# Graph network layers with layer norms over batched node features

A Trainium2 kernel in raw Bass, and a series of changes to it. Each change is traced through the code, then its result is given.

The kernel records each engine's instructions in a `Queues` object: every `Q.op` returns a token, `number` turns the tokens that are waited on into semaphore counts, and `replay` emits the queues with those waits. The nonzero pattern of the adjacency matrix lies in SBUF as fp16 in `Bm`, and node features are split into a high and a low fp16 half, so one output tile is a sum of 32 matmuls over 16 node tiles in one PSUM bank, plus a conditional part queued by `low_pass`. `product` runs four tiles interleaved over the node tiles in banks 0 to 3 and then twelve tiles one at a time in the same banks. Between matmuls `Tasks` resumes up to two generators (`work1`, `work2`, `work3`), which read finished banks, transpose and multiply in banks 4 to 7 and apply the layer norm. `bfree[b]` holds the tokens of the last queued read of a bank, and `unread[b]` says that a task's read of the bank has not been queued yet.

## The inputs

The reference program's inputs, by name, type and shape:

~~~text
x: float32 [8, 2048, 64]
adj: float32 [2048, 2048]
L0_gnn_embedding: float32 [2048, 16]
L0_gnn_weight: float32 [16, 3, 64, 64]
L0_gnn_bias: float32 [16, 64]
L1_gnn_a: float32 [128, 1]
L2_gnn_W: float32 [64, 64]
L2_gnn_b: float32 [64]
L3_gnn_intervention_value: float32 [1, 64]
L3_gnn_W1: float32 [64, 128]
L3_gnn_b1: float32 [64]
L3_gnn_W2: float32 [64, 64]
L3_gnn_b2: float32 [64]
~~~

## The kernel

This version passes the check below. Parts that the changes do not touch are left out, as marked.

~~~python
import numpy as np
import concourse.bass as bass
from concourse import mybir
from contextlib import ExitStack
F32 = mybir.dt.float32
F16 = mybir.dt.float16
I32 = mybir.dt.int32
ALU = mybir.AluOpType
ACT = mybir.ActivationFunctionType
AX = mybir.AxisListType
NT = 16
B, C, D = 8, 64, 16
BC = B * C
N = 2048
PE, AC, DV, PO, SP = "tensor", "scalar", "vector", "gpsimd", "sync"
ENGINES = (PE, AC, DV, PO, SP)
class Tok:
    def __init__(self, section, sem=None, val=0):
        self.section, self.sem, self.val, self.used = section, sem, val, False
def tokens(waits):
    for w in waits:
        if isinstance(w, (list, tuple)):
            yield from tokens(w)
        elif w is not None:
            yield w
class Queues:
    def __init__(self, sems):
        self.q = {e: [] for e in ENGINES}
        self.sems = sems
        self.section = None
        self.dma = {}
    def op(self, eng, fn, *waits):
        tok = Tok(self.section)
        flat = list(tokens(waits))
        for w in flat:
            assert w.section is None or w.section == self.section, "a wait on what may not run"
            w.used = True
        self.q[eng].append((self.section, fn, flat, tok))
        return tok
    def load(self, eng, out, in_, sem, *waits):
        tok = Tok(self.section, sem, self.dma.get(id(sem), 0) + 16)
        self.dma[id(sem)] = tok.val
        self.op(eng, lambda e: (e.dma_start(out, in_).then_inc(sem, 16), None)[1], *waits)
        return tok
    def number(self):
        for eng in ENGINES:
            count = {}
            for section, _, _, tok in self.q[eng]:
                if tok.used and tok.sem is None:
                    count[section] = count.get(section, 0) + 1
                    tok.sem, tok.val = self.sems[eng, section], count[section]
    def replay(self, eng, e, flags):
        seen = {}
        items, k = self.q[eng], 0
        def emit(item, seen):
            _, fn, waits, tok = item
            need = {}
            for w in waits:
                if seen.get(id(w.sem), 0) < w.val:
                    need[id(w.sem)] = (w.sem, max(w.val, need.get(id(w.sem), (0, 0))[1]))
            for key, (sem, val) in need.items():
                e.wait_ge(sem, val)
                seen[key] = val
            ins = fn(e)
            if tok.used:
                ins.then_inc(tok.sem, 1)
        while k < len(items):
# ... lines 68 to 71 left out
            if section is None:
                for item in items[k:end]:
                    emit(item, seen)
            else:
                with e.If(flags[eng, section]()):
                    inner = dict(seen)
# ... lines 78 to 80 left out
def gnn_kernel(nc, x_in, at_in, a_in, embt_in, emb_in, w0_in, w0b_in, wl_in, w1t_in, w2t_in,
               w1_in, w2_in, b1_in, rows_in, out):
    ctx = ExitStack()
    with ctx:
        def sb(name, shape, dt):
            return ctx.enter_context(nc.sbuf_tensor(name, shape, dt))
        def sem(name):
            return ctx.enter_context(nc.semaphore(name))
        Bm = sb("Bm", [128, NT, N], F16)
        S0 = sb("S0", [128, NT, 1024], F16)
        S1 = sb("S1", [128, NT, 1024], F16)
        X = sb("X", [128, NT, BC], F32)
        R = sb("R", [128, 3, N], F32)
        W01 = sb("W01", [128, 2, 1024], F16)
        W2 = sb("W2", [128, 2, 1024], F16)
        T3 = sb("T3", [128, 3072], F32)
        M2 = sb("M2", [128, 2048], F32)
        bdh = sb("bdh", [128, 4, 128], F16)
        bdl = sb("bdl", [128, 4, 128], F16)
        i16 = sb("i16", [128, 128], F16)
        i32 = sb("i32", [128, 128], F32)
        ones = sb("ones", [128, 128], F32)
        emb = sb("emb", [128, NT, D], F32)
        rows = sb("rows", [128, 5, C], F32)
        b1c = sb("b1c", [128, 1], F32)
        b1s = sb("b1s", [128, 3], F32)
        b2s = sb("b2s", [128, 4, C], F32)
        nrm = sb("nrm", [128, 3, C], F32)
        st = sb("st", [128, 12], F32)
        sr = sb("sr", [128, 12], F32)
        fl = sb("fl", [128, 5], F32)
        fr = sb("fr", [128, 5], F32)
        fi = sb("fi", [128, 2], I32)
        cs = sb("cs", [128, 64], F32)
        ra = sb("ra", [128, 8, NT], F32)
        xm = sb("xm", [128, NT], F32)
        sm = sb("sm", [128, 2, 32], F32)
        PS = ctx.enter_context(nc.psum_tensor("PS", [128, 4096], F32))
        blo = nc.dram_tensor("blo", [NT, 128, NT, 128], F16, kind="Internal").ap()
        rmax, rmin, nr, sg1, sg0, deg, r2, cw = (ra[:, k, :] for k in range(8))
        def bank(b):
            return PS[:, b * 512:(b + 1) * 512]
        def bank16(b):
            return bank(b).bitcast(F16)
        def col(k):
            return cs[:, k:k + 1]
        def grid(ap, n=C):
            return ap.rearrange("p (b c) -> p b c", c=n)
        def spread(ap8):
            return ap8.unsqueeze(2).broadcast_to([128, B, C])
        def each_b(ap64):
            return ap64.unsqueeze(1).broadcast_to([128, B, C])
        sems = {(e, s): sem(f"s_{e}_{s}") for e in ENGINES for s in (None, "G", "H")}
        Q = Queues(sems)
# ... lines 135 to 141 left out
        s_out = [sem(f"s_out{k}") for k in range(2)]
        def pe(fn, *w): return Q.op(PE, fn, *w)
        def act(fn, *w): return Q.op(AC, fn, *w)
        def dve(fn, *w): return Q.op(DV, fn, *w)
        def pool(fn, *w): return Q.op(PO, fn, *w)
        def mm(o, l, r, start, stop, *w):
            return pe(lambda e: e.matmul(o, l, r, start=start, stop=stop), *w)
        def transpose(o, i, ident, *w):
            return pe(lambda e: e.transpose(o, i, ident), *w)
        def ts(o, i, s1, s2, o1, o2, *w, on=DV):
            return Q.op(on, lambda e: e.tensor_scalar(o, i, s1, s2, o1, o2) if o2 is not None
                        else e.tensor_scalar(o, i, s1, None, o1), *w)
        def tt(o, a, b, f, *w, on=DV):
            return Q.op(on, lambda e: e.tensor_tensor(o, a, b, f), *w)
        def stt(o, a, s, b, f, g, *w):
            return dve(lambda e: e.scalar_tensor_tensor(out=o, in0=a, scalar=s, in1=b, op0=f, op1=g), *w)
        def red(o, i, f, *w, absolute=False):
            return dve(lambda e: e.tensor_reduce(o, i, op=f, axis=AX.X, apply_absolute_value=absolute), *w)
        def fn(o, i, func, *w, **kw):
            return act(lambda e: e.activation(o, i, func, **kw), *w)
        def copy(on, o, i, *w):
            if on == AC:
                return fn(o, i, ACT.Copy, *w)
            return Q.op(on, lambda e: e.tensor_copy(o, i), *w)
        bfree = {b: [] for b in range(8)}
        unread = {b: False for b in range(8)}
        z0 = pool(lambda e: e.memset(i32[:, :], 0.0))
        z1 = pool(lambda e: e.memset(ones[:, :], 1.0))
        k_i32 = pool(lambda e: e.affine_select(out=i32[:, :], in_=i32[:, :], compare_op=ALU.not_equal, fill=1.0,
                                               base=0, pattern=[[-1, 128]], channel_multiplier=1), z0)
        k_i16 = pool(lambda e: e.tensor_copy(i16[:, :], i32[:, :]), k_i32)
        k_one = z1
        k_st = pool(lambda e: e.memset(st[:, :], 0.0))
        bds = M2[:, 1536:2048].rearrange("p (k m) -> p k m", k=4)
        z_bd = pool(lambda e: e.memset(bds, 0.0))
        Wa, Wb = T3[:, 0:1024], T3[:, 1024:2048]
        NB = T3[:, 2048:3072].rearrange("p (t c) -> p t c", c=C)
        embt = T3[0:D, 0:1536]
# ... lines 180 to 185 left out
        def load_small(o, i, *w):
            return Q.load(AC, o, i, next(small), *w)
        for jt in range(NT):
            x_ready.append(Q.load(AC, X[:, jt, :], xr[jt], s_x[jt % 4],
                                  x_ready[jt - 4] if jt >= 4 else None))
            if jt == 0:
                l_emb = load_small(emb[:, :, :], emb_in.rearrange("(t p) d -> p t d", p=128))
                l_et = load_small(embt, embt_in[:, 0:1536])
                l_et2 = load_small(embt2, embt_in[:, 1536:2048])
                l_rows = load_small(rows[:, :, :], rows_in.rearrange("p (k c) -> p k c", c=C))
                l_bias = load_small(nrm[0:D, 2, :], w0b_in)
                l_b1 = load_small(b1c[:, :], b1_in)
# ... lines 198 to 202 left out
        for t in range(NT):
            src = embt[:, t * 128:(t + 1) * 128] if t < 12 else embt2[:, (t - 12) * 128:(t - 11) * 128]
            k_nb = mm(PS[:, 3072 + t * C:3072 + (t + 1) * C], src, nrm[0:D, 2, :], True, True,
                      l_et, l_et2, l_bias)
# ... lines 207 to 211 left out
        SX = 64.0
        p0 = [None] * NT
        def xpart(S, jt):
            return S[:, jt, :].rearrange("p (b k c) -> p b k c", k=2, c=C)[:, :, 0, :]
        def tpart(S, jt):
            return S[:, jt, :].rearrange("p (b k c) -> p b k c", k=2, c=C)[:, :, 1, :]
        def split(jt, scale, *w):
            a = fn(xpart(S0, jt), grid(X[:, jt, :]), ACT.Copy, *w, scale=scale)
            return stt(xpart(S1, jt), grid(X[:, jt, :]), scale, xpart(S0, jt), ALU.mult, ALU.subtract, a, *w)
# ... lines 221 to 224 left out
        def ring(src):
            nonlocal nring
            k = nring % 3
            nring += 1
            return k, Q.load(SP, R[:, k, :], src, s_ring[k], ring_tok[k])
        last = {}
        def pair(b, it, jt, rh, rl, *w):
            mm(bank(b), Bm[:, jt, it * 128:(it + 1) * 128], rh(jt), jt == 0, False, *w)
            return mm(bank(b), Bm[:, jt, it * 128:(it + 1) * 128], rl(jt), False, jt == NT - 1)
        gload = {"n": 0, "tok": [None, None], "saved": None}
        def low_pass(tiles, banks, rh, *w):
            keep = Q.section
            Q.section = "G"
            for it, b in zip(tiles, banks):
                k = gload["n"] % 2
                gload["n"] += 1
                dst = R[:, 2, k * 1024:(k + 1) * 1024].bitcast(F16).rearrange("p (t i) -> p t i", i=128)
                ld = Q.load(SP, dst, blo[it], s_gb[k], gload["tok"][k], gload["saved"])
                for jt in range(NT):
                    m = mm(bank(b), dst[:, jt, :], rh(jt), False, False, ld, *w)
                gload["tok"][k] = m
            Q.section = keep
        class Tasks:
            def __init__(self, width=2):
                self.wait, self.active, self.turn, self.width = [], [], 0, width
            def add(self, gen):
                self.wait.append(gen)
            def slot(self):
                while len(self.active) < self.width and self.wait:
                    self.active.append(self.wait.pop(0))
                if not self.active:
                    return False
                self.turn += 1
                g = self.active[self.turn % len(self.active)]
                if next(g, "end") == "end":
                    self.active.remove(g)
                return True
            def until(self, cond):
                while not cond():
                    assert self.slot()
        def product(first, singles, banks, rh, rl, ready, evac, tasks, every=4, w=()):
            fb = banks[:len(first)]
            n = 0
            for jt in range(NT):
                if jt == NT - 1:
                    tasks.until(lambda: ready(jt) is not None)
                    low_pass(first, fb, rh, [ready(j) for j in range(NT)], *w)
                for it, b in zip(first, fb):
                    if jt == 0:
                        tasks.until(lambda: not unread[b])
                    if ready(jt) is None:
                        tasks.until(lambda: ready(jt) is not None)
                    t = pair(b, it, jt, rh, rl, ready(jt), bfree[b] if jt == 0 else None, *w)
                    last[it] = t
                    n += 2
                    if n % every == 0:
                        tasks.slot()
            for it, b in zip(first, fb):
                evac(it, b, last[it])
            for k, it in enumerate(singles):
                b = banks[k % len(banks)]
                tasks.until(lambda: not unread[b])
                for jt in range(NT):
                    if jt == NT - 1:
                        low_pass([it], [b], rh, *w)
                    t = pair(b, it, jt, rh, rl, bfree[b] if jt == 0 else None, *w)
                    n += 2
                    if n % every == 0:
                        tasks.slot()
                evac(it, b, t)
        xdone = [None] * NT
        for jt in range(NT):
            k, tok = ring(atr[jt])
            b01 = ts(Bm[:, jt, :], R[:, k, :], 0.0, None, ALU.not_equal, None, tok)
            ring_tok[k] = b01
            xt = split(jt, SX, x_ready[jt])
            mx = red(xm[:, jt:jt + 1], X[:, jt, :], ALU.max, absolute=True)
            p0[jt] = [b01, xt]
        def rx(S):
            return lambda jt: xpart(S, jt)
# ... lines 305 to 307 left out
        def row_stats(it):
            nonlocal jtok
            k, tok = ring(ar[it])
            a = red(rmax[:, it:it + 1], R[:, k, :], ALU.max, tok)
            n1 = ts(nr[:, it:it + 1], rmax[:, it:it + 1], -1.0, None, ALU.mult, None, a)
            b = red(rmin[:, it:it + 1], R[:, k, :], ALU.min)
            c = fn(junk, R[:, k, :], ACT.Sign, tok, n1, jtok, bias=nr[:, it:it + 1],
                   accum_out=sg1[:, it:it + 1])
            d = fn(junk, R[:, k, :], ACT.Sign, c, accum_out=sg0[:, it:it + 1])
            jtok = d
            ring_tok[k] = [b, d]
            st_r[it] = [a, b, c, d]
        t1_done = [None] * NT
        def evac1(it, b, tok):
            if Q.section is None and st_r[it] is None:
                row_stats(it)
            a = fn(tpart(S0, it), grid(bank(b)), ACT.Copy, tok, st_r[it][0] if Q.section is None else None,
                   scale=rmax[:, it:it + 1])
            t = stt(tpart(S1, it), grid(bank(b)), rmax[:, it:it + 1], tpart(S0, it), ALU.mult, ALU.subtract,
                    a, st_r[it][0] if Q.section is None else None)
            bfree[b] = [t]
            t1_done[it] = t
        none = Tasks()
        def first_product():
            for jt in range(NT):
                for it in range(8):
                    last[it] = pair(it, it, jt, rx(S0), rx(S1), p0[jt], bfree[it] if jt == 0 else None)
            for it in range(8):
                evac1(it, it, last[it])
            for it in range(8, NT):
                b = it - 8
                for jt in range(NT):
                    t = pair(b, it, jt, rx(S0), rx(S1), bfree[b] if jt == 0 else None)
                evac1(it, b, t)
            return t
# ... lines 343 to 362 left out
        m0 = tt(col(cTmp), one_of(0), one_of(1), ALU.max, ar1)
        def recip_scale(dst, src, num, *w):
            a = ts(col(dst), src, 1e-30, 1.0 / num, ALU.max, ALU.mult, *w)
            return dve(lambda e: e.reciprocal(col(dst), col(dst)), a)
# ... lines 367 to 370 left out
        def halves(hi, lo, src, c, *w):
            a = fn(hi, src, ACT.Copy, *w, scale=c)
            return stt(lo, src, c, hi, ALU.mult, ALU.subtract, a, *w)
# ... lines 374 to 391 left out
        def span(dst, *w):
            a = tt(col(dst), col(cS), col(cS), ALU.mult, *w)
            b = ts(col(dst), col(dst), 2.0, 1.0, ALU.mult, ALU.max, a)
            return tt(col(dst), col(dst), col(cX), ALU.mult, b)
# ... lines 396 to 404 left out
        def load_flags(eng):
            def do(e):
                v = e.value_load(fi[0:1, 0:1])
                u = e.value_load(fi[0:1, 1:2])
                flags[eng, "G"] = lambda: v
                flags[eng, "H"] = lambda: u
                return e.nop()
            return Q.op(eng, do, g1, g2)
# ... lines 413 to 454 left out
        for it in range(NT):
            b = it % 8
            for jt in range(NT):
                if jt == NT - 1:
                    low_pass([it], [b], rx(S0), u)
                t = pair(b, it, jt, rx(S0), rx(S1), u, gx, t1_done[it - 8] if it >= 8 else None)
            evac1(it, b, t)
        gdve = t1_done[NT - 1]
        dve(lambda e: e.nop(), gdve)
        act(lambda e: e.nop(), gdve)
        Q.section = None
        fence = dve(lambda e: e.nop())
        for k in range(NT):
            t1_done[k] = fence
        for k in range(8):
            bfree[k] = [fence]
        u = tt(col(cE), col(cSX), col(cS0), ALU.mult, c1, c2, c3, q0)
        u = dve(lambda e: e.reciprocal(col(cE), col(cE)), u)
        e_emb = dve(lambda e: e.tensor_scalar(emb[:, :, :], emb[:, :, :], col(cE), None, ALU.mult), u, l_emb)
        e_r2 = ts(r2, rmax, 2.0, None, ALU.mult, None)
        u = ts(col(cTmp), col(cS), 1.0, 1.0 / 2048, ALU.add, ALU.mult)
        lam = dve(lambda e: e.reciprocal(col(cLam), col(cTmp)), u)
        u = tt(col(cEb), col(cLam), col(cLam), ALU.mult, lam)
        e_epsL = ts(col(cEb), col(cEb), 1e-5, None, ALU.mult, None, u)
        u = tt(col(cTmp), col(cLam), col(cLam), ALU.mult)
        u = dve(lambda e: e.reciprocal(col(cTmp), col(cTmp)), u)
        n_in1 = [ts(col(45), col(cTmp), 1.0 / C, None, ALU.mult, None, u),
                 ts(col(46), col(cTmp), 1e-5, None, ALU.mult, None),
                 ts(col(47), col(cTmp), 0.0, 1.0 / C, ALU.mult, ALU.add),
                 ts(col(48), col(cTmp), 0.0, 1e-5, ALU.mult, ALU.add)]
        LN_11 = (col(47), col(48))
        LN_1L = (col(45), col(46))
        LN_LL = (col(47), col(48))
        LN_LL = (col(45), col(48))
        LN_L1 = (col(47), col(cEb))
        u = ts(deg, deg, 1.0, None, ALU.add, None)
        u = ts(cw, deg, col(cWL), None, ALU.mult, None, u, q1)
        e_cw = dve(lambda e: e.reciprocal(cw, cw), u)
        e_lb = ts(b2s[:, 3, :], rows[:, 0, :], col(cLam), None, ALU.mult, None, lam)
        u = ts(col(cSmax), col(cS), 1.0, None, ALU.max, None)
        u = ts(col(33), one_of(10), 8.0, None, ALU.max, None, u)
        scal = []
        for t in range(3):
            a = tt(col(34), col(33), col(cSmax), ALU.mult, u)
            b = recip_scale(cs_sv + t, col(34), 32768.0, a)
            c = tt(col(35), one_of(6), col(cS), ALU.mult)
            c = tt(col(35), col(35), one_of(5), ALU.add, c)
            c = tt(col(35), col(35), col(33), ALU.mult, c)
            c = tt(col(35), col(35), one_of(8), ALU.add, c)
            d = recip_scale(cs_sh + t, col(35), 32768.0, c)
            f1 = tt(col(36), col(cs_sv + t), col(cW1), ALU.mult, b)
            f1 = dve(lambda e: e.reciprocal(col(36), col(36)), f1)
            f1 = tt(col(cs_ch + t), col(36), col(cs_sh + t), ALU.mult, f1, d)
            f2 = tt(b1s[:, t:t + 1], b1c[:, :], col(cs_sh + t), ALU.mult)
            g3 = tt(col(37), one_of(7), col(35), ALU.mult, f1)
            u = tt(col(33), col(37), one_of(9), ALU.add, g3)
            scal += [f1, f2, u]
            g3 = tt(col(38 + 0), col(cs_sh + t), col(cW2), ALU.mult)
            g3 = dve(lambda e: e.reciprocal(col(38), col(38)), g3)
            if t < 2:
                a = tt(col(34), col(33), col(cSmax), ALU.mult, u)
                b = recip_scale(cs_sv + t + 1, col(34), 32768.0, a)
                sc = col(cs_sv + t + 1)
            else:
                sc, b = col(cLam), None
            k5 = tt(col(cs_cv + t), col(38), sc, ALU.mult, g3, b)
            u = ts(b2s[:, t, :], rows[:, 1, :], sc, None, ALU.mult, None)
            scal += [k5, u]
        u = dve(lambda e: e.reciprocal(col(39), col(cLam)))
        k_v0 = tt(col(cV1), col(cs_sv), col(39), ALU.mult, u)
        u = dve(lambda e: e.tensor_copy(rows[0:1, 2, :], rows[0:1, 2, :]))
        scal += [k_v0, u, e_lb, e_cw, lam, e_epsL] + n_in1
        scales_done = scal[-1]
        nln = [0]
        sq_free = [None, None]
        def layernorm(it, y, cols, dst=None):
            slot = nln[0] % 2
            nln[0] += 1
            sq = M2[:, 1024 + slot * 512:1536 + slot * 512]
            s = sm[:, slot, :]
            xt = X[:, it, :]
            a = red(s[:, 0:8], grid(xt), ALU.add, y, sq_free[slot])
            a = ts(s[:, 8:16], s[:, 0:8], -1.0 / C, None, ALU.mult, None, a)
            xc = tt(grid(xt), grid(xt), spread(s[:, 8:16]), ALU.add, a)
            a = fn(sq, xt, ACT.Square, xc, sq_free[slot])
            yield None
            b = red(s[:, 0:8], grid(sq), ALU.add, a)
            b = ts(s[:, 16:24], s[:, 0:8], cols[0], cols[1], ALU.mult, ALU.add, b, scales_done)
            b = fn(s[:, 24:32], s[:, 16:24], ACT.Sqrt, b)
            yield None
            b = dve(lambda e: e.reciprocal(s[:, 16:24], s[:, 24:32]), b)
            o = X[:, it, :] if dst is None else dst
            t = tt(grid(o), grid(xt), spread(s[:, 16:24]), ALU.mult, b)
            sq_free[slot] = t
            yield t
        def run(gen):
            for t in gen:
                pass
            return t
        TA = T3[:, :].bitcast(F16).rearrange("p (g k n) -> p g k n", k=8, n=128)
        ta_free = [c_nb, c_nb]
        nb_all = []
        for it in range(NT):
            nb_all.append(tt(grid(X[:, it, :]), grid(X[:, it, :]), each_b(NB[:, it, :]), ALU.add,
                             c_nb, fence, on=PO))
        ta_free = [[nb_all[-1], h0, h1], [nb_all[-1], h0, h1]]
        xsum = M2[:, 512:1024]
        erow = M2[:, 0:512]
        z = pool(lambda e: e.memset(xsum, 0.0), jtok, fence)
        xs_tok = [z]
        l0_done = [None] * NT
# ... lines 566 to 571 left out
        def work0(it, t2a, slot):
            T2 = R[:, 0, :].bitcast(F16)[:, slot * 1024:(slot + 1) * 1024]
            g3 = TA[:, 3 * slot:3 * slot + 3]
            ok = []
            for g, (src, w1) in enumerate(((S0[:, it, :], None), (S1[:, it, :], None), (T2, t2a))):
                b = tb[tbi[0] % 2]
                tbi[0] += 1
                for k in range(B):
                    t = transpose(bank16(b)[:, k * 128:(k + 1) * 128], src[:, k * 128:(k + 1) * 128], i16[:, :],
                                  bfree[b], w1, k_i16, t1_done[it])
                c = copy(AC if g != 1 else DV, g3[:, g, :, :].rearrange("p k n -> p (k n)"), bank16(b), t,
                         ta_free[slot])
                bfree[b] = [c]
# ... lines 585 to 620 left out
        def evac2(it, b, tok):
            slot = cnt0[0] % 2
            cnt0[0] += 1
            T2 = R[:, 0, :].bitcast(F16)[:, slot * 1024:(slot + 1) * 1024].rearrange(
                "p (b k c) -> p b k c", k=2, c=C)
            a = fn(T2[:, :, 0, :], grid(bank(b)), ACT.Copy, tok, tfree[slot], e_r2, ring_tok,
                   scale=r2[:, it:it + 1])
            t = stt(T2[:, :, 1, :], grid(bank(b)), r2[:, it:it + 1], T2[:, :, 0, :], ALU.mult, ALU.subtract,
                    a, e_r2)
            bfree[b] = [t]
            tasks.add(work0(it, t, slot))
        def rt(S):
            return lambda jt: tpart(S, jt)
# ... lines 634 to 644 left out
        for it in range(2, NT):
            b = it % 2
            for jt in range(NT):
# ... lines 648 to 650 left out
                if jt % 2 == 1:
                    tasks.slot()
            tasks.until(lambda: len(tasks.wait) < 2 and (len(tasks.wait) < 1 or done0[it - 2] is not None))
            tasks.until(lambda: done0[it - 2] is not None)
            tasks.slot()
# ... lines 656 to 670 left out
        E = S1[:, :, :].rearrange("p t n -> p (t n)").bitcast(F32).rearrange("p (t n) -> p t n", t=NT)
# ... lines 672 to 724 left out
        def work1(it):
            y = tt(X[:, it, :], X[:, it, :], erow, ALU.add, k_er, fence)
            for t in layernorm(it, y, LN_1L):
                if t is None:
                    yield
            H, L = sets[0]
            a = copy(AC, H[:, it, :], X[:, it, :], t)
            b = tt(L[:, it, :], X[:, it, :], H[:, it, :], ALU.subtract, a, on=PO)
            xready[it] = t
            ready[0][it] = [a, b]
            yield
        for it in range(NT):
            tasks.add(work1(it))
        def region(k):
            pieces = [T3[:, i * 512:(i + 1) * 512] for i in range(6)]
            w = [W01[:, i, :].bitcast(F32) for i in range(2)] + [W2[:, i, :].bitcast(F32) for i in range(2)]
            r = [R[:, 1, i * 512:(i + 1) * 512] for i in range(4)] + [R[:, 0, i * 512:(i + 1) * 512] for i in range(4)]
            return (pieces + w + r)[k]
        def halves_of(k):
            v = region(k).bitcast(F16)
            return v[:, 0:512], v[:, 512:1024]
        taux = [4, 5, 6, 7]
        nx = [0]
        def aux():
            b = taux[nx[0] % len(taux)]
            nx[0] += 1
            return b
        free = {}
        def transposed(dst, src, on, w):
            b = aux()
            for k in range(8):
                t = transpose(bank16(b)[:, k * 128:(k + 1) * 128], src[k], i16[:, :], bfree[b], w)
            c = copy(on, dst, bank16(b), t, free.get(id(dst)))
            bfree[b] = [c]
            return c, t
        ring_use = {}
        def take(k):
            return ring_use.get(k)
        def work2(it, b, tok, slot):
            k0 = 5 * slot
            z = region(k0)
            zh, zl = halves_of(k0 + 1)
            zt = region(k0 + 2).bitcast(F16)
            a = stt(z, bank(b), rmax[:, it:it + 1], X[:, it, :], ALU.mult, ALU.add, tok, xready[it],
                    take(k0), fence)
            bfree[b] = [a]
            unread[b] = False
            p = copy(AC, zh, z, a, take(k0 + 1))
            q = tt(zl, z, zh, ALU.subtract, p, on=PO)
            xb = tt(grid(X[:, it, :]), grid(X[:, it, :]), each_b(b2s[:, 3, :]), ALU.add, a, on=PO)
            ring_use[k0] = [p, q]
            yield
            ab = aux()
            for k in range(8):
                src = (zh, zl)[k // 4][:, (k % 4) * 128:(k % 4 + 1) * 128]
                t = transpose(bank16(ab)[:, k * 128:(k + 1) * 128], src, i16[:, :], bfree[ab], p, q)
            ring_use[k0 + 1] = t
            c = copy(AC, zt, bank16(ab), t, take(k0 + 2))
            bfree[ab] = [c]
            yield
            ab = aux()
            for k in range(4):
                o = bank(ab)[:, k * 128:(k + 1) * 128]
                lh, ll = zt[:, k * 128:(k + 1) * 128], zt[:, (k + 4) * 128:(k + 5) * 128]
                mm(o, lh, bdh[:, 3, :], True, False, bfree[ab], c, w_ready)
                mm(o, lh, bdl[:, 3, :], False, False)
                t = mm(o, ll, bdh[:, 3, :], False, True)
            ring_use[k0 + 2] = t
            y = stt(X[:, it, :], bank(ab), cw[:, it:it + 1], X[:, it, :], ALU.mult, ALU.add, t, xb, e_cw)
            bfree[ab] = [y]
            yield
            for t in layernorm(it, y, LN_LL):
                if t is None:
                    yield
            xready[it] = t
            H, L = sets[1]
            src = X[:, it, :]
            w = t
            if it == 0:
                src = R[:, 0, 1536:2048]
                w = copy(PO, src, X[:, 0, :], t, scales_done)
                v = ts(grid(src[0:1, :]), rows[0:1, 2:3, :].broadcast_to([1, B, C]), col(cLam)[0:1, :], None,
                       ALU.mult, None, w)
                w = v
            p = fn(H[:, it, :], src, ACT.Copy, w, scale=col(cV1))
            q = stt(L[:, it, :], src, col(cV1), H[:, it, :], ALU.mult, ALU.subtract, p)
            ready[1][it] = [p, q]
            yield
        def rs(S):
            return lambda jt: S[:, jt, :]
        slots = [0]
        prev = {"tasks": tasks}
        def next_evac(work):
            def evac(it, b, tok):
                unread[b] = True
                s = slots[0] % 2
                slots[0] += 1
                tasks.add(work(it, b, tok, s))
            return evac
        product([0, 1, 2, 3], list(range(4, NT)), [0, 1, 2, 3], rs(sets[0][0]), rs(sets[0][1]),
                lambda jt: ready[0][jt], next_evac(work2), tasks)
        outs = []
        orr = out.rearrange("b (t p) c -> t p b c", p=128)
        def make3(t):
            H0, L0 = sets[(t + 1) % 2]
            H1, L1 = sets[t % 2]
            def work3(it, b, tok, slot):
                k0 = 6 * slot
                eh, el = halves_of(k0)
                et = region(k0 + 1).bitcast(F16)
                vt = region(k0 + 2).bitcast(F16)
                hh = region(k0 + 3)
                h16, hl16 = halves_of(k0 + 4)
                vv = region(k0 + 5)
                a = fn(eh, bank(b), ACT.Copy, tok, take(k0), fence, scale=rmax[:, it:it + 1])
                q = stt(el, bank(b), rmax[:, it:it + 1], eh, ALU.mult, ALU.subtract, a)
                bfree[b] = [q]
                unread[b] = False
                if t == 2:
                    xb = tt(grid(X[:, it, :]), grid(X[:, it, :]), each_b(b2s[:, 2, :]), ALU.add,
                            xready[it], scales_done, on=PO)
                ab = aux()
                for k in range(8):
                    src = (H0, L0)[k // 4][:, it, (k % 4) * 128:(k % 4 + 1) * 128]
                    tv = transpose(bank16(ab)[:, k * 128:(k + 1) * 128], src, i16[:, :], bfree[ab],
                                   ready[1 + t][it])
                cv = copy(AC, vt, bank16(ab), tv, take(k0 + 2))
                bfree[ab] = [cv]
                yield
                ab = aux()
                for k in range(8):
                    src = (eh, el)[k // 4][:, (k % 4) * 128:(k % 4 + 1) * 128]
                    te = transpose(bank16(ab)[:, k * 128:(k + 1) * 128], src, i16[:, :], bfree[ab], q)
                ring_use[k0] = te
                ce = copy(DV, et, bank16(ab), te, take(k0 + 1))
                bfree[ab] = [ce]
                yield
                ab = aux()
                for k in range(4):
                    o = bank(ab)[:, k * 128:(k + 1) * 128]
                    vh, vl = vt[:, k * 128:(k + 1) * 128], vt[:, (k + 4) * 128:(k + 5) * 128]
                    ehh, ell = et[:, k * 128:(k + 1) * 128], et[:, (k + 4) * 128:(k + 5) * 128]
                    mm(o, bdh[:, 0, :], vh, True, False, bfree[ab], ce, cv, w_ready)
                    mm(o, bdh[:, 0, :], vl, False, False)
                    mm(o, bdl[:, 0, :], vh, False, False)
                    mm(o, bdh[:, 1, :], ehh, False, False)
                    mm(o, bdh[:, 1, :], ell, False, False)
                    m = mm(o, bdl[:, 1, :], ehh, False, True)
                ring_use[k0 + 1] = m
                ring_use[k0 + 2] = m
                r = fn(hh, bank(ab), ACT.Relu, m, take(k0 + 3), scales_done,
                       scale=col(cs_ch + t), bias=b1s[:, t:t + 1])
                bfree[ab] = [r]
                p = copy(DV, h16, hh, r, take(k0 + 4))
                q = tt(hl16, hh, h16, ALU.subtract, p, on=PO)
                ring_use[k0 + 3] = q
                yield
                ab = aux()
                for k in range(4):
                    o = bank(ab)[:, k * 128:(k + 1) * 128]
                    lh, ll = h16[:, k * 128:(k + 1) * 128], hl16[:, k * 128:(k + 1) * 128]
                    mm(o, lh, bdh[:, 2, :], True, False, bfree[ab], p, q)
                    mm(o, lh, bdl[:, 2, :], False, False)
                    m = mm(o, ll, bdh[:, 2, :], False, True)
                ring_use[k0 + 4] = m
                if t < 2:
                    v = stt(grid(vv), grid(bank(ab)), col(cs_cv + t), each_b(b2s[:, t, :]), ALU.mult, ALU.add,
                            m, take(k0 + 5), scales_done)
                    bfree[ab] = [v]
                    p = copy(AC, H1[:, it, :], vv, v)
                    q = tt(L1[:, it, :], vv, H1[:, it, :], ALU.subtract, p, on=PO)
                    ring_use[k0 + 5] = q
                    ready[2 + t][it] = [p, q]
                    yield
                else:
                    y = stt(X[:, it, :], bank(ab), col(cs_cv + t), X[:, it, :], ALU.mult, ALU.add, m, xb)
                    bfree[ab] = [y]
                    yield
                    for tk in layernorm(it, y, LN_L1):
                        if tk is None:
                            yield
                    outs.append(Q.load(SP, orr[it], grid(X[:, it, :]), s_out[len(outs) % 2],
                                       tk, outs[-2] if len(outs) >= 2 else None))
                    yield
            return work3
        for t in range(3):
            Hs, Ls = sets[(t + 1) % 2]
            product([0, 1, 2, 3], list(range(4, NT)), [0, 1, 2, 3], rs(Hs), rs(Ls),
                    lambda jt, t=t: ready[1 + t][jt], next_evac(make3(t)), tasks)
        while tasks.slot():
            pass
        Q.op(SP, lambda e: e.nop(), outs[-2:])
        Q.number()
        block = ctx.enter_context(nc.Block())
        @block.tensor
        def _(e):
            Q.replay(PE, e, flags)
        @block.vector
        def _(e):
            Q.replay(DV, e, flags)
        @block.scalar
        def _(e):
            Q.replay(AC, e, flags)
        @block.gpsimd
        def _(e):
            Q.replay(PO, e, flags)
        @block.sync
        def _(e):
            Q.replay(SP, e, flags)
_OUTS = [((8, 2048, 64), "float32")]
def kernel(**inputs):
    import concourse.bacc as _bacc
    from concourse.bass_utils import run_bass_kernel_spmd as _run
    def arr(name):
        return np.asarray(inputs[name])
    x, adj = arr("x"), arr("adj")
    emb, w0 = arr("L0_gnn_embedding"), arr("L0_gnn_weight")
    w1 = arr("L3_gnn_W1")
    rows = np.stack([arr("L2_gnn_b"), arr("L3_gnn_b2"), arr("L3_gnn_intervention_value")[0],
                     arr("L1_gnn_a")[:64, 0], arr("L1_gnn_a")[64:, 0]])
    b1 = arr("L3_gnn_b1")
    host = {
# ... lines 947 to 959 left out
        "rows_in": np.tile(rows.reshape(1, 320), (128, 1)),
# ... lines 961 to 963 left out
    for name, a in host.items():
        a = np.ascontiguousarray(a)
        arrays[name] = a
        args.append(nc.dram_tensor(name, a.shape, mybir.dt.from_np(a.dtype), kind="ExternalInput").ap())
    o = nc.dram_tensor("out_0", _OUTS[0][0], F32, kind="ExternalOutput").ap()
# ... lines 969 to 972 left out
~~~

## The check

Each version is built for the chip and then run in the instruction-level simulator with its race detector on. The run must end, and the outputs must be finite and agree with the reference within bounds. A version can fail by a data race (a PSUM bank conflict among them), a semaphore race, a deadlock, NaN or inf, wrong values, a read of memory that it has not written, or a refusal by the build. The simulator fills memory that was never written with NaN and refuses most reads of bytes that still belong to an earlier tile.

## Change 1, to the kernel above

~~~diff
--- before.py
+++ after.py
@@ -542,7 +542,11 @@
             b = ts(s[:, 16:24], s[:, 0:8], cols[0], cols[1], ALU.mult, ALU.add, b, scales_done)
             b = fn(s[:, 24:32], s[:, 16:24], ACT.Sqrt, b)
             yield None
-            b = dve(lambda e: e.reciprocal(s[:, 16:24], s[:, 24:32]), b)
+            b = dve(lambda e: e.reciprocal(s[:, 24:32], s[:, 24:32]), b)
+            c = tt(s[:, 0:8], s[:, 24:32], s[:, 24:32], ALU.mult, b)
+            c = tt(s[:, 0:8], s[:, 0:8], s[:, 16:24], ALU.mult, c)
+            c = ts(s[:, 0:8], s[:, 0:8], -0.5, 1.5, ALU.mult, ALU.add, c)
+            b = tt(s[:, 16:24], s[:, 24:32], s[:, 0:8], ALU.mult, c)
             o = X[:, it, :] if dst is None else dst
             t = tt(grid(o), grid(xt), spread(s[:, 16:24]), ALU.mult, b)
             sq_free[slot] = t
~~~

The change follows the reciprocal in `layernorm` with one Newton step for the inverse square root, computed in the slices of `s`. Two things are to be checked: whether `s[:, 16:24]` still holds the value given to `ACT.Sqrt` when the refinement multiplies by it, and whether `sq_free[slot]` keeps any other `layernorm` from using `s[:, 0:8]` until the final multiply is done.

The `ts` with `cols[0], cols[1]` writes the scaled variance v into `s[:, 16:24]`, and `ACT.Sqrt` reads it and writes `s[:, 24:32]`. The reciprocal now works in place on `s[:, 24:32]`, giving r. The first `tt` puts r² into `s[:, 0:8]`, whose sum that `ts` has already consumed. The second multiplies by `s[:, 16:24]`, which nothing has written since, and the third forms 1.5 − 0.5·v·r². Only the last `tt` overwrites `s[:, 16:24]`. Each instruction waits on the one before through `b` or `c`, which the Trainium skill's page "VectorE: DVE Perf Modes" asks for in a read after write on that engine. So v is intact when it is used.

`slot` is `nln[0] % 2`, and `Tasks` keeps two generators in alternate turns, so two live layer norms hold different slots. The five instructions lie between the second `yield None` and `yield t`, so no other generator's instruction falls among them. `t` waits on the last `b`, and `sq_free[slot] = t`. The slot's next user starts with `red(s[:, 0:8], grid(xt), ALU.add, y, sq_free[slot])`, behind the whole chain.

Verdict: it passes the check.

Result: the version passed the check.

## Change 2, on top of change 1

~~~diff
--- before.py
+++ after.py
@@ -117,6 +117,8 @@
         sm = sb("sm", [128, 2, 32], F32)
         PS = ctx.enter_context(nc.psum_tensor("PS", [128, 4096], F32))
         blo = nc.dram_tensor("blo", [NT, 128, NT, 128], F16, kind="Internal").ap()
+        vmx = sb("vmx", [128, NT], F32)
+        vm = [None] * NT
         rmax, rmin, nr, sg1, sg0, deg, r2, cw = (ra[:, k, :] for k in range(8))
         def bank(b):
             return PS[:, b * 512:(b + 1) * 512]
@@ -262,7 +264,7 @@
             def until(self, cond):
                 while not cond():
                     assert self.slot()
-        def product(first, singles, banks, rh, rl, ready, evac, tasks, every=4, w=()):
+        def product(first, singles, banks, rh, rl, ready, evac, tasks, mid=None, every=4, w=()):
             fb = banks[:len(first)]
             n = 0
             for jt in range(NT):
@@ -279,6 +281,8 @@
                     n += 2
                     if n % every == 0:
                         tasks.slot()
+            if mid is not None:
+                mid()
             for it, b in zip(first, fb):
                 evac(it, b, last[it])
             for k, it in enumerate(singles):
@@ -492,34 +496,36 @@
         e_cw = dve(lambda e: e.reciprocal(cw, cw), u)
         e_lb = ts(b2s[:, 3, :], rows[:, 0, :], col(cLam), None, ALU.mult, None, lam)
         u = ts(col(cSmax), col(cS), 1.0, None, ALU.max, None)
-        u = ts(col(33), one_of(10), 8.0, None, ALU.max, None, u)
-        scal = []
-        for t in range(3):
-            a = tt(col(34), col(33), col(cSmax), ALU.mult, u)
-            b = recip_scale(cs_sv + t, col(34), 32768.0, a)
-            c = tt(col(35), one_of(6), col(cS), ALU.mult)
+        def v_scale(t, v, *w):
+            a = tt(col(50 + t), v, col(cSmax), ALU.mult, *w)
+            a = ts(col(50 + t), col(50 + t), 1e-30, 1.0 / 32768, ALU.max, ALU.mult, a)
+            return dve(lambda e: e.reciprocal(col(cs_sv + t), col(50 + t)), a)
+        def step_scales(t, v, *w):
+            c = tt(col(35), one_of(6), col(cS), ALU.mult, *w)
             c = tt(col(35), col(35), one_of(5), ALU.add, c)
-            c = tt(col(35), col(35), col(33), ALU.mult, c)
+            c = tt(col(35), col(35), v, ALU.mult, c)
             c = tt(col(35), col(35), one_of(8), ALU.add, c)
             d = recip_scale(cs_sh + t, col(35), 32768.0, c)
-            f1 = tt(col(36), col(cs_sv + t), col(cW1), ALU.mult, b)
+            f1 = tt(col(36), col(cs_sv + t), col(cW1), ALU.mult, d)
             f1 = dve(lambda e: e.reciprocal(col(36), col(36)), f1)
-            f1 = tt(col(cs_ch + t), col(36), col(cs_sh + t), ALU.mult, f1, d)
+            f1 = tt(col(cs_ch + t), col(36), col(cs_sh + t), ALU.mult, f1)
             f2 = tt(b1s[:, t:t + 1], b1c[:, :], col(cs_sh + t), ALU.mult)
-            g3 = tt(col(37), one_of(7), col(35), ALU.mult, f1)
-            u = tt(col(33), col(37), one_of(9), ALU.add, g3)
-            scal += [f1, f2, u]
-            g3 = tt(col(38 + 0), col(cs_sh + t), col(cW2), ALU.mult)
+            g3 = tt(col(38), col(cs_sh + t), col(cW2), ALU.mult)
             g3 = dve(lambda e: e.reciprocal(col(38), col(38)), g3)
             if t < 2:
-                a = tt(col(34), col(33), col(cSmax), ALU.mult, u)
-                b = recip_scale(cs_sv + t + 1, col(34), 32768.0, a)
-                sc = col(cs_sv + t + 1)
+                g4 = tt(col(37), one_of(7), col(35), ALU.mult)
+                g4 = tt(col(33), col(37), one_of(9), ALU.add, g4)
+                g4 = v_scale(t + 1, col(33), g4)
+                by = col(cs_sv + t + 1)
             else:
-                sc, b = col(cLam), None
-            k5 = tt(col(cs_cv + t), col(38), sc, ALU.mult, g3, b)
-            u = ts(b2s[:, t, :], rows[:, 1, :], sc, None, ALU.mult, None)
-            scal += [k5, u]
+                by, g4 = col(cLam), None
+            k5 = tt(col(cs_cv + t), col(38), by, ALU.mult, g3, g4)
+            k6 = ts(b2s[:, t, :], rows[:, 1, :], by, None, ALU.mult, None, g4)
+            return [f1, f2, k5, k6]
+        v0 = ts(col(32), one_of(10), 8.0, None, ALU.max, None, u)
+        v0 = v_scale(0, col(32), v0)
+        step_tok = {0: step_scales(0, col(32), v0)}
+        scal = list(step_tok[0])
         u = dve(lambda e: e.reciprocal(col(39), col(cLam)))
         k_v0 = tt(col(cV1), col(cs_sv), col(39), ALU.mult, u)
         u = dve(lambda e: e.tensor_copy(rows[0:1, 2, :], rows[0:1, 2, :]))
@@ -846,7 +852,7 @@
                 unread[b] = False
                 if t == 2:
                     xb = tt(grid(X[:, it, :]), grid(X[:, it, :]), each_b(b2s[:, 2, :]), ALU.add,
-                            xready[it], scales_done, on=PO)
+                            xready[it], step_tok[t], on=PO)
                 ab = aux()
                 for k in range(8):
                     src = (H0, L0)[k // 4][:, it, (k % 4) * 128:(k % 4 + 1) * 128]
@@ -893,11 +899,12 @@
                 ring_use[k0 + 4] = m
                 if t < 2:
                     v = stt(grid(vv), grid(bank(ab)), col(cs_cv + t), each_b(b2s[:, t, :]), ALU.mult, ALU.add,
-                            m, take(k0 + 5), scales_done)
+                            m, take(k0 + 5), step_tok[t])
                     bfree[ab] = [v]
                     p = copy(AC, H1[:, it, :], vv, v)
+                    vm[it] = red(vmx[:, it:it + 1], vv, ALU.max, v, absolute=True)
                     q = tt(L1[:, it, :], vv, H1[:, it, :], ALU.subtract, p, on=PO)
-                    ring_use[k0 + 5] = q
+                    ring_use[k0 + 5] = [q, vm[it]]
                     ready[2 + t][it] = [p, q]
                     yield
                 else:
@@ -911,10 +918,19 @@
                                        tk, outs[-2] if len(outs) >= 2 else None))
                     yield
             return work3
+        def measure(t):
+            def mid():
+                a = red(fl[:, 0:1], vmx[:, :], ALU.max, vm)
+                b = pool(lambda e: e.partition_all_reduce(fr[:, 0:1], fl[:, 0:1], 128,
+                                                          bass.bass_isa.ReduceOp.max), a)
+                c = tt(col(32), fr[:, 0:1], col(50 + t), ALU.mult, b)
+                step_tok[t] = step_scales(t, col(32), c)
+            return mid
         for t in range(3):
             Hs, Ls = sets[(t + 1) % 2]
             product([0, 1, 2, 3], list(range(4, NT)), [0, 1, 2, 3], rs(Hs), rs(Ls),
-                    lambda jt, t=t: ready[1 + t][jt], next_evac(make3(t)), tasks)
+                    lambda jt, t=t: ready[1 + t][jt], next_evac(make3(t)), tasks,
+                    mid=measure(t) if t else None)
         while tasks.slot():
             pass
         Q.op(SP, lambda e: e.nop(), outs[-2:])
~~~

The change recomputes the scales of the second and third steps from a measured maximum of `vv`, gathered in `vmx` and reduced by `measure` through the new `mid` hook. Two things are to be checked: whether the `ACT.Relu` reading `col(cs_ch + t)` and `b1s` is ordered after `step_scales(t)` writes them, and whether all of `vmx` is written before `measure(t)` reduces it.

`product` calls `mid()` before the first `evac`, so for `t` 1 and 2 `step_scales(t)` is on the vector queue before any `work3` of that step exists; `step_scales(0)` is queued before every product. Inside `work3`, `ce = copy(DV, et, ...)` is a later vector instruction. The matmuls into `bank(ab)` wait on `ce`, and the `ACT.Relu` waits on `m`. `f1` and `f2` are in `step_tok[t]`, which `v` or `xb` waits on, so both increment the vector semaphore and `number` gives `ce` a higher count. The Trainium skill's page "TensorE: Matmul & The Clock Gate" calls VectorE's queue strict FIFO, so that count includes both writes. The `ACT.Relu` follows them.

Column `it` of `vmx` is written by `vm[it] = red(...)`, queued before `ready[2 + t][it]` is set. The product of step `t` reads the list that step `t - 1` filled, and its `jt` loop resumes tasks until all 16 entries are set. When `mid()` runs, all 16 `vm` tokens belong to step `t - 1`. `red(fl[:, 0:1], vmx[:, :], ALU.max, vm)` waits on every one, and `b` and `c` follow it in turn.

Verdict: it passes the check.

Result: the version passed the check.

## Change 3, on top of change 2

~~~diff
--- before.py
+++ after.py
@@ -852,7 +852,7 @@
                 unread[b] = False
                 if t == 2:
                     xb = tt(grid(X[:, it, :]), grid(X[:, it, :]), each_b(b2s[:, 2, :]), ALU.add,
-                            xready[it], step_tok[t], on=PO)
+                            xready[it], scales_done, on=PO)
                 ab = aux()
                 for k in range(8):
                     src = (H0, L0)[k // 4][:, it, (k % 4) * 128:(k % 4 + 1) * 128]
~~~

The change replaces `step_tok[t]` by `scales_done` among the waits of the gpsimd addition `xb` in the last step. Two things are to be checked: whether `xb` is ordered after the `step_scales(2)` instruction that writes `b2s[:, 2, :]`, and whether `xready[it]` and the wait of `y` on `xb` keep all accesses to `X[:, it, :]` in order.

`k6` of `step_scales(2)` writes `b2s[:, 2, :]` on the vector engine. It is queued by `measure(2)`, behind `c`, and `c` waits on the gpsimd `partition_all_reduce` token `b`. `scales_done` is `scal[-1]`, the last entry of `n_in1`, which is the `ts` into `col(48)` queued before any `step_scales`. `xready[it]` is the final multiply of `work2`'s layer norm, also queued earlier. Neither token's count reaches `k6`.

On the gpsimd queue the first `xb` stands behind `b`. Once `b` is done both its waits are already met, so it can read `b2s[:, 2, :]` while the vector engine is still going through `c` and the chain that ends in `k6`. No wait runs from `k6` to `xb`, nor from `xb` to `k6`, so the read and the write are unordered. `xb` can add a bias slice that `k6` has not yet produced.

The accesses to `X[:, it, :]` are in order: `xb` waits on `xready[it]` and stands behind `b`, whose wait on `a` and so on the `vm` tokens also covers the reads of it in `work2`, and `y` waits on `m, xb`. The race is on `b2s`.

Verdict: it fails with a data race.

Result: the version failed with a data race.

~~~text
RaceCondition: Single-core race (core 0)
WRITE(b2s) without proper synchronization with prior op READ(b2s) which is Pool instruction #169, but this WRITE is only synchronized with Pool instructions through #166.
Prior Instruction I-25835 :  PL TensorTensor out=[dt.float32@X_set:[[8192, 128], [1, 512]]] in=[dt.float32@X_set:[[8192, 128], [1, 512]], dt.float32@b2s_set+128:[[256, 128], [0, 8], [1, 64]]] op=AluOpType.add  update:S[s_gpsimd_None]++1
Current Instruction I-23379 : DVE TensorScalarPtr out=[dt.float32@b2s_set+128:[[256, 128], [1, 64]]] in=[dt.float32@rows_set+64:[[320, 128], [1, 64]], dt.float32@cs_set+7:[[64, 128], [1, 1]]] op0=AluOpType.mult reverse0=False op1=AluOpType.bypass reverse1=False apply_transpose=False is_tensor_scalar_addr=False is_scalar_tensor_tensor=False is_tensor_tensor_scan=False negate_second_output=False 
~~~

## Change 4, on top of change 2

~~~diff
--- before.py
+++ after.py
@@ -882,7 +882,7 @@
                     m = mm(o, bdl[:, 1, :], ehh, False, True)
                 ring_use[k0 + 1] = m
                 ring_use[k0 + 2] = m
-                r = fn(hh, bank(ab), ACT.Relu, m, take(k0 + 3), scales_done,
+                r = fn(hh, bank(ab), ACT.Relu, m, take(k0 + 3), step_tok[t],
                        scale=col(cs_ch + t), bias=b1s[:, t:t + 1])
                 bfree[ab] = [r]
                 p = copy(DV, h16, hh, r, take(k0 + 4))
~~~

The change replaces `scales_done` by `step_tok[t]` among the waits of the `ACT.Relu` in `work3`. Two things are to be checked: whether `step_tok[t]` is assigned before any `work3` of step `t` looks it up, and whether the scalar engine's wait on `step_scales(t)` can be met without work queued behind that wait, the `vm` and `partition_all_reduce` chain included.

`step_tok = {0: step_scales(0, col(32), v0)}` is set before any product. For `t` 1 and 2, `mid()` assigns `step_tok[t]`, and `product` calls `mid()` before the loop of `evac` calls that adds the first `work3` of that step; the singles add theirs later still. The lookup happens only when a generator is resumed, and a leftover generator of the preceding step uses its own `t` from `make3(t)`. The entry is always there.

The list holds `f1`, `f2`, `k5` and `k6`, all vector tokens, of which `emit` waits on the highest count. For `t` 1 and 2 they follow `c` of `measure`, which waits on `b`, which waits on `a`, which waits on the 16 `vm` tokens. Each of those follows a `v`, an `m` and an `ACT.Relu` of step `t - 1`. All of these were queued before `mid()`, because `vm[it]` is set before the `ready` entry that the `jt` loop requires.

A token exists only after its own `Q.op`, and each queue replays in that order. Every wait thus points to an instruction recorded earlier, so the scalar engine never waits on work behind its own wait.

Verdict: it passes the check.

Result: the version passed the check.
